# A change to a kernel

A Trainium2 kernel in raw Bass. Each change is traced through the code before it is run; then its result is given, and at the end why.

## The inputs

From the reference program:

~~~python
kernel_name = 'mk_vit_tower_cls_d2_tok_img1024_r4_e57fae'
~~~

The reference program's inputs, by name, type and shape:

~~~text
x: float32 [32, 256, 256, 1]
cls_tok: float32 [1, 1, 256]
L0_tok_Wa: float32 [1024, 1]
L0_tok_ba: float32 [1]
L0_tok_Wd1: float32 [3072, 3]
L0_tok_bd1: float32 [3]
L0_tok_Wd2: float32 [12288, 3]
L0_tok_bd2: float32 [3]
L0_tok_Wd3: float32 [49152, 3]
L0_tok_bd3: float32 [3]
L0_attn_wq: float32 [1024, 256]
L0_attn_wk: float32 [256, 256]
L0_attn_wv: float32 [256, 256]
L0_attn_wo: float32 [256, 1024]
L0_attn_q_norm_w: float32 [1024]
L0_attn_k_norm_w: float32 [256]
L0_ffn_weight: float8_e4m3fn [256, 256]
L0_ffn_weight_scale: float32 []
L0_ffn_bias: float32 [256]
L1_attn_w_qkv: float32 [768, 256]
L1_attn_w_proj: float32 [256, 256]
L1_attn_b_proj: float32 [256]
L1_attn_q_gamma: float32 [16]
L1_attn_q_beta: float32 [16]
L1_attn_k_gamma: float32 [16]
L1_attn_k_beta: float32 [16]
L1_ffn_w_gate: float32 [8, 256]
L1_ffn_w1: float32 [8, 256, 128]
L1_ffn_w2: float32 [8, 128, 256]
L1_ffn_w3: float32 [8, 256, 128]
L1_ffn_sw1: float32 [256, 256]
L1_ffn_sw2: float32 [256, 256]
L1_ffn_sw3: float32 [256, 256]
L1_ffn_expert_bias: float32 [8]
~~~

## The kernel

This version passes the check below. Parts that the changes do not touch are left out, as marked.

~~~python
from contextlib import ExitStack
import numpy as np
import concourse.bass as bass
from concourse import mybir
ALU = mybir.AluOpType
ACT = mybir.ActivationFunctionType
F32 = mybir.dt.float32
BF16 = mybir.dt.bfloat16
U8 = mybir.dt.uint8
I32 = mybir.dt.int32
AX_X = mybir.AxisListType.X
ABSMAX = bass.bass_isa.ReduceOp.absmax
P = 128
NB = 32
T = 257
TP = T + 1
C = 2
TT = 86
TILES = [(0, 86), (86, 86), (172, 85)]
H = 16
KV = 4
WINDOW = 128
NE = 8
HID = 128
NCOL = NB * 3
# ... lines 26 to 31 left out
MASKED = -1e30
SLOPES = [float(np.float32(np.float32(2.0 ** (-8.0 / H)) ** np.float32(n + 1))) for n in range(H)]
class Signal:
    def __init__(self, sem, per):
        self.sem, self.per = sem, per
    def wait(self, eng, i, k):
        eng.wait_ge(self.sem, i * self.per + k)
class Chain:
    def __init__(self, eng, sem, per, i):
        self.eng, self.sem, self.per, self.i, self.n = eng, sem, per, i, 0
    def mark(self, ins):
        self.n += 1
        ins.then_inc(self.sem, 1)
    def sync(self):
        self.eng.wait_ge(self.sem, self.i * self.per + self.n)
    def step(self, ins):
        self.mark(ins)
        self.sync()
    def end(self):
        assert self.n == self.per, (self.n, self.per)
def build_tower(nc, a, out):
    with ExitStack() as ctx:
        def sb(name, shape, dt=F32):
            return ctx.enter_context(nc.sbuf_tensor("t_" + name, shape, dt))
        def sem(name):
            return ctx.enter_context(nc.semaphore(name))
        def signal(name, per):
            return Signal(sem(name), per)
        PS = ctx.enter_context(nc.psum_tensor("PS", [P, 8, 512], F32))
        loads = []
        def table(name, shape, dt=F32):
            t = sb(name, shape, dt)
            loads.append((t, a[name]))
            return t
# ... lines 66 to 75 left out
        wp1 = table("wp1", [P, 4, 256])
        gb1 = table("gb1", [P, 4])
        wg = table("wg", [P, C, NE])
        sw13 = table("sw13", [P, C, 512])
# ... lines 80 to 85 left out
        wscale = table("wscale", [P, 10])
        ident = table("ident", [P, P])
        block16 = table("block16", [P, P])
        rotate = table("rotate", [P, P])
# ... lines 90 to 106 left out
        wmean = sb("wmean", [P, C, 32])
        img = sb("img", [P, 512])
        lohi = sb("lohi", [P, 2, 256])
        coef = sb("coef", [P, 504])
# ... lines 111 to 151 left out
        zz = sb("zz", [P, 4, T])
        osb = sb("osb", [TT, 3, 256])
        lg = sb("lg", [TT, NCOL, NE])
        tables_loaded = sem("tables_loaded")
        gates_zeroed = sem("gates_zeroed")
        dve_setup = sem("dve_setup")
        act_setup = sem("act_setup")
        image_loaded = sem("image_loaded")
        image_read = signal("image_read", 1)
        dots_ready = signal("dots_ready", 1)
        logits_summed = signal("logits_summed", 1)
# ... lines 163 to 211 left out
        probs1 = signal("probs1", H)
        pv1 = signal("pv1", 4)
        z_ready = signal("z_ready", 4)
        sums_spread = signal("sums_spread", 1)
        y1_ready = signal("y1_ready", 1)
        proj1_done = signal("proj1_done", 1)
        gates = signal("gates", 1)
        gates_kept = signal("gates_kept", 2)
        up_done = signal("up_done", 1)
        silu_exp = signal("silu_exp", 1)
        hh_ready = signal("hh_ready", 1)
        out_tok = signal("out_tok", 3)
        out_copied = signal("out_copied", 3)
        out_stored = sem("out_stored")
        dve_chain = sem("dve_chain")
        act_chain = sem("act_chain")
        def inside(host, at, shape):
            names = " ".join("abcd"[:len(shape)])
            sizes = {"abcd"[n]: shape[n] for n in range(len(shape))}
            return host[0:TT, at:at + int(np.prod(shape))].rearrange(f"p ({names}) -> p {names}", **sizes)
        qkf = qk[:, :, :].rearrange("p n t -> p (n t)")
        sqf = sq[:, :, :].rearrange("p n t -> p (n t)")
        N8 = NCOL * NE
        prob = inside(p1f, 0, [NCOL, NE])
        rt = inside(p1f, N8, [NCOL, NE])
        rk = inside(p1f, 2 * N8, [NCOL, NE])
        onehot = inside(p1f, 3 * N8, [NCOL, 2, NE])
        group = inside(p1f, 5 * N8, [NCOL, 2, NE])
        ge = inside(qkf, 0, [NCOL * 2, NE])
        g4 = inside(qkf, 2 * N8, [3, NCOL, 4])
        oh = inside(sqf, 0, [8, 64])
        ohw = inside(sqf, 512, [8, 64])
        he = inside(sqf, 1024, [8, HID])
        hs = inside(sqf, 2048, [8, HID])
        r1 = sb("r1", [TT, NCOL])
        weight = sb("weight", [TT, NCOL, 2])
        cnt = sb("cnt", [P, NE])
        offs = sb("offs", [TT, NE])
        u8sb = vx[0:NE, :, :, :].rearrange("p t g n -> p (t g n)")[:, 0:NE * 2 * HID]\
            .rearrange("p (g s n) -> p g s n", s=2, n=HID)
        ew1 = wq0
        ew3 = wo0[:, :, :].rearrange("p (c a) n -> p c (a n)", c=C)
        ew2 = biasf[:, :].bitcast(F32)[:, 0:NE * 256]\
            .rearrange("p (g n) -> p g n", g=NE)
        images_done = sem("images_done")
        experts_loaded = sem("experts_loaded")
        u64 = sb("u64", [64, 2 * HID])
        oht = p1f[0:64, 7 * N8:7 * N8 + 8 * TT]
        acct = sb("acct", [64, HID])
        accT = sb("accT", [P, 64])
        r8 = osb[0:8, 0, :]
        table_hidden = signal("table_hidden", 1)
        hidden_copied = sem("hidden_copied")
        u64_loaded = sem("u64_loaded")
        pairs_stored = sem("pairs_stored")
        pair_dram = nc.dram_tensor("pair_hidden", (NE, NE, 2, HID), F32, kind="Internal").ap()
        counts_ready = sem("counts_ready")
        counts_summed = sem("counts_summed")
        onehots_ready = signal("onehots_ready", 1)
        onehots_turned = signal("onehots_turned", 1)
        turned_copied = signal("turned_copied", 1)
        routed_up = signal("routed_up", 1)
        routed_exp = signal("routed_exp", 1)
        routed_h = signal("routed_h", 1)
        routed_added = signal("routed_added", 1)
        acc_copied = sem("acc_copied")
        acc_turned = sem("acc_turned")
        accT_ready = sem("accT_ready")
        routed_out = sem("routed_out")
        rows_loaded = sem("rows_loaded")
        rows_ready = sem("rows_ready")
        rows_stored = sem("rows_stored")
        tail_chain = sem("tail_chain")
        SETUP_DVE = 29
        SETUP_ACT = 4
        DVE_STEPS = 113
        ACT_STEPS = 6
        ROUNDS = NCOL // 4
        def wait_next(eng, count, signal):
            eng.reg_add(count, count, 1)
            eng.wait_ge(tables_loaded, 16 * len(loads))
            eng.wait_ge(signal.sem, count)
        block = ctx.enter_context(nc.Block())
        @block.sync
        def _(sp):
            for t, src in loads:
                sp.dma_start(t if isinstance(t, bass.AP) else t[:], src).then_inc(tables_loaded, 16)
            with sp.Fori(0, NB) as i:
                image_read.wait(sp, i, 0)
                sp.dma_start(img[:, :], a["x"][bass.ds(i, 1), :, :].rearrange("a p n -> (a p) n"))\
                    .then_inc(image_loaded, 16)
            sp.wait_ge(images_done, 1)
            sp.dma_start(ew1[:, :, :], a["ew1"]).then_inc(experts_loaded, 16)
            sp.dma_start(ew3, a["ew3"].rearrange("p c n -> p c n")).then_inc(experts_loaded, 16)
            sp.dma_start(ew2, a["ew2"]).then_inc(experts_loaded, 16)
            sp.wait_ge(hidden_copied, 2)
            sp.dma_start(pair_dram, u8sb).then_inc(pairs_stored, 16)
            sp.wait_ge(pairs_stored, 16)
            sp.dma_start(u64[:, :], pair_dram.rearrange("e g s n -> (e g) (s n)")).then_inc(u64_loaded, 16)
            sp.wait_ge(out_stored, 32 * NB)
            sp.dma_start(r8, out[NB - 1, 0:8, :]).then_inc(rows_loaded, 16)
            sp.wait_ge(rows_ready, 1)
            sp.dma_start(out[NB - 1, 0:8, :], r8).then_inc(rows_stored, 16)
            sp.wait_ge(rows_stored, 16)
        @block.gpsimd
        def _(pool):
            n_ln = pool.alloc_register("n_ln")
            pool.reg_mov(n_ln, 0)
            with pool.Fori(0, NB) as i:
                wait_next(pool, n_ln, ln_done[1])
                pool.partition_all_reduce(amax[:, :, :], xn[:, :, :], P, ABSMAX).then_inc(absmax_done.sem, 1)
        @block.tensor
        def _(pe):
            def mm(o, l, r, start=True, stop=True, loose=False):
                return pe.matmul(o, l, r, start=start, stop=stop, skip_group_check=loose)
            pe.wait_ge(tables_loaded, 16 * len(loads))
            pe.wait_ge(dve_setup, SETUP_DVE)
            pe.wait_ge(act_setup, SETUP_ACT)
            n_rec = pe.alloc_register("n_rec")
            pe.reg_mov(n_rec, 0)
            with pe.Fori(0, NB) as i:
                def layernorm(n, src):
                    h_ready.wait(pe, i, n + 1)
                    for c in range(C):
                        m = mm(PS[:, 6, 0:T], ones256[:, :], src[:, c, :], c == 0, c == C - 1)
                    m.then_inc(ln_mean.sem, 1)
                    ln_squared.wait(pe, i, n + 1)
                    for c in range(C):
                        m = mm(PS[:, 7, 0:T], ones256[:, :], csq[:, c, :], c == 0, c == C - 1)
                    m.then_inc(ln_var.sem, 1)
                    ln_done[n].wait(pe, i, 1)
                dots_ready.wait(pe, i, 1)
                mm(PS[:, 0, 0:10], ones[:, :], dots[:, :]).then_inc(logits_summed.sem, 1)
                wait_next(pe, n_rec, rec_ready)
                for r in range(8):
                    m = pe.transpose(PS[0:64, 1 + r // 4, (r % 4) * P:(r % 4 + 1) * P],
                                     rec[:, 168 + 64 * r:168 + 64 * (r + 1)], ident[:, :])
                m.then_inc(rec_turned.sem, 1)
                layernorm(0, h0)
                for n in range(12):
                    w, j = (wq0, n) if n < 8 else (wk0, n - 8)
                    if n >= 6:
                        qk0_copied.wait(pe, i, n - 5)
                    for c in range(C):
                        m = mm(PS[:, n % 6, 0:T], w[:, c, j * P:(j + 1) * P], xn[:, c, :], c == 0, c == C - 1)
                    m.then_inc(qk0_proj.sem, 1)
                for t, (t0, tn) in enumerate(TILES):
                    qk0_copied.wait(pe, i, 7 + t)
                    for c in range(C):
                        m = mm(PS[0:tn, t, 0:256], xn[:, c, t0:t0 + tn], wv0[:, c, :], c == 0, c == C - 1)
                    m.then_inc(v0_proj.sem, 1)
                qk0_squared.wait(pe, i, 12)
                for n in range(12):
                    first, last = n in (0, 8), n in (7, 11)
                    m = mm(PS[:, 6 + n // 8, 0:T], (ones1024 if n < 8 else ones512)[:, :], sq[:, n, :], first, last)
                m.then_inc(qk0_sums.sem, 1)
                qk0_bf16.wait(pe, i, 2)
                v0_ready.wait(pe, i, 3)
                for h in range(H):
                    half, j, g = slice(64 * (h % 2), 64 * (h % 2) + 64), h // 2, h // 4
                    if h >= 4:
                        rowmax0.wait(pe, i, h - 3)
                    for (t0, tn), (k0, kn), kc in zip(TILES, KR0, KC0):
                        m = mm(PS[0:tn, h % 4, kc:kc + kn], qkb[half, j, t0:t0 + tn],
                               qkb[half, 8 + g, k0:k0 + kn])
                    m.then_inc(rough0.sem, 1)
                rowmax0.wait(pe, i, H)
                for t, (t0, tn) in enumerate(TILES):
                    m = pe.transpose(PS[0:H, 6, t0:t0 + tn], mtok[0:tn, t, :], ident[0:tn, 0:tn])
                m.then_inc(max0_turned.sem, 1)
                shift0_ready.wait(pe, i, 1)
                def score0(h):
                    half, j, g = slice(64 * (h % 2), 64 * (h % 2) + 64), h // 2, h // 4
                    if h >= 3:
                        biased0.wait(pe, i, h - 2)
                    for t in range(3):
                        (q0, qn), c0 = QR0[t], QC0[t]
                        mm(PS[0:TT, h % 3, c0:c0 + qn], qk[half, 8 + g, t * TT:(t + 1) * TT],
                           qk[half, j, q0:q0 + qn], True, False)
                        m = mm(PS[0:TT, h % 3, c0:c0 + qn], pick[:, h, :], shift[:, q0:q0 + qn], False, True)
                    m.then_inc(scores0.sem, 1)
                score0(0)
                score0(1)
                for h in range(H):
                    probs0.wait(pe, i, h + 1)
                    if h >= 3:
                        y0_ready.wait(pe, i, h - 2)
                    lo = 64 if h % 2 == 0 else 0
# ... lines 400 to 445 left out
                for t, (t0, tn) in enumerate(TILES):
                    m = pe.transpose(PS[0:H, 6, t0:t0 + tn], mtok[0:tn, t, :], ident[0:tn, 0:tn])
                m.then_inc(max1_turned.sem, 1)
                shift1_ready.wait(pe, i, 1)
                def score1(h):
                    c, r, par = h // 8, 32 * (h % 8 // 2), h % 2
                    if h >= 2:
                        probs1.wait(pe, i, h - 1)
                    for t in range(3):
                        bank = 3 * (h % 2) + t
                        mm(PS[0:TT, bank, 0:T], k1[r:r + 32, par, c, t * TT:(t + 1) * TT],
                           qr[r:r + 32, c, :], True, False)
                        m = mm(PS[0:TT, bank, 0:T], pick[:, h, :], shift[:, :], False, True)
                    m.then_inc(scores1.sem, 1)
                def context1(g):
                    probs1.wait(pe, i, 4 * g + 4)
                    if g >= 2:
                        z_ready.wait(pe, i, g - 1)
                    for t, (_, tn) in enumerate(TILES):
                        for k in range(4):
                            h = 4 * g + k
                            m = mm(PS[32 * k:32 * k + 32, 6 + g % 2, 0:T], v1x[0:tn, t, h, :],
                                   pr1[0:tn, h % 8, t, :], t == 0, t == 2)
                    m.then_inc(pv1.sem, 1)
                for h in range(H):
                    score1(h)
                    if h % 4 == 1 and h > 4:
                        context1(h // 4 - 1)
                context1(3)
                z_ready.wait(pe, i, 4)
                for n in range(4):
                    m = mm(PS[:, n, 0:T], spread[:, :], zz[:, n, :])
                m.then_inc(sums_spread.sem, 1)
                y1_ready.wait(pe, i, 1)
                for c in range(C):
                    for n in range(4):
                        m = mm(PS[:, 4 + c, 0:T], wp1[:, n, c * P:(c + 1) * P], zz[:, n, :], n == 0, n == 3)
                m.then_inc(proj1_done.sem, 1)
                layernorm(3, h3)
                for t, (t0, tn) in enumerate(TILES):
                    for c in range(C):
                        m = mm(PS[0:tn, 0, t * NE:(t + 1) * NE], xn[:, c, t0:t0 + tn], wg[:, c, :],
                               c == 0, c == C - 1)
                m.then_inc(gates.sem, 1)
                for n in range(4):
                    for c in range(C):
                        m = mm(PS[:, 1 + n, 0:T], sw13[:, c, n * P:(n + 1) * P], xn[:, c, :], c == 0, c == C - 1)
                m.then_inc(up_done.sem, 1)
                hh_ready.wait(pe, i, 1)
                for t, (t0, tn) in enumerate(TILES):
                    o = PS[0:tn, 5 + t, 0:256]
                    mm(o, cen[:, 0, t0:t0 + tn], sw2[:, 0, :], True, False, loose=True)
                    mm(o, cen[:, 1, t0:t0 + tn], sw2[:, 1, :], False, False, loose=True)
                    for c in range(C):
                        m = mm(PS[0:tn, 5 + t, c * P:(c + 1) * P], h3[:, c, t0:t0 + tn], ident[:, :],
                               False, c == C - 1, loose=True)
                    m.then_inc(out_tok.sem, 1)
                gates_kept.wait(pe, i, 2)
                out_copied.wait(pe, i, 3)
                m = None
            pe.transpose(PS[0:64, 0, 0:P], ident[:, 0:64], ident[:, :]).then_inc(images_done, 1)
            pe.wait_ge(experts_loaded, 48)
            for s, w in enumerate((ew1, ew3)):
                for b in range(2):
                    for c in range(C):
                        m = mm(PS[0:8, 2 * s + b, 0:512], xn[:, c, 0:8], w[:, c, 512 * b:512 * (b + 1)],
                               c == 0, c == C - 1)
            m.then_inc(table_hidden.sem, 1)
            pe.wait_ge(counts_ready, 1)
            mm(PS[:, 4, 0:NE], ones[0:TT, :], cnt[0:TT, :]).then_inc(counts_summed, 1)
            pe.wait_ge(u64_loaded, 16)
            pe.wait_ge(hidden_copied, 2)
            n_onehots = pe.alloc_register("n_onehots")
            pe.reg_mov(n_onehots, 0)
            with pe.Fori(0, ROUNDS) as r:
                wait_next(pe, n_onehots, onehots_ready)
                for n in range(8):
                    m = pe.transpose(PS[0:64, 4 + n // 4, (n % 4) * TT:(n % 4 + 1) * TT], ohw[:, n, :],
                                     ident[0:TT, 0:TT])
                m.then_inc(onehots_turned.sem, 1)
                turned_copied.wait(pe, r, 1)
                for n in range(8):
                    m = mm(PS[0:TT, n // 2, 256 * (n % 2):256 * (n % 2) + 256], oht[:, n * TT:(n + 1) * TT],
                           u64[:, :])
                m.then_inc(routed_up.sem, 1)
                routed_h.wait(pe, r, 1)
                for n in range(8):
                    m = mm(PS[0:64, 6, 0:HID], oh[:, n, :], hs[:, n, :], n == 0, n == 7)
                m.then_inc(routed_added.sem, 1)
            pe.wait_ge(acc_copied, ROUNDS + 1)
            pe.transpose(PS[:, 4, 0:64], acct[:, :], ident[0:64, 0:64]).then_inc(acc_turned, 1)
            pe.wait_ge(accT_ready, 1)
            turned = accT[:, :].rearrange("p (e g) -> p g e", g=NE)
            for g in range(NE):
                m = mm(PS[0:8, 5, 0:256], turned[:, g, :], ew2[:, g, :], g == 0, g == NE - 1)
            m.then_inc(routed_out, 1)
        @block.scalar
        def _(act):
            A = nc.scalar.activation
            act.wait_ge(tables_loaded, 16 * len(loads))
            A(h0[:, :, 0:1], clst[:, :].rearrange("p (c a) -> p c a", a=1), ACT.Copy).then_inc(act_setup, 1)
            A(gb1[:, 0:1], gb1[:, 0:1], ACT.Copy, scale=0.25).then_inc(act_setup, 1)
            A(gb1[:, 2:3], gb1[:, 2:3], ACT.Copy, scale=0.25).then_inc(act_setup, 1)
            A(qkw0[:, 0:8], qkw0[:, 0:8], ACT.Copy, scale=0.125).then_inc(act_setup, 1)
            act.wait_ge(act_setup, SETUP_ACT)
            act.wait_ge(dve_setup, SETUP_DVE)
            with act.Fori(0, NB) as i:
                ch = Chain(act, act_chain, ACT_STEPS, i)
                def layernorm(n):
                    ln_centred.wait(act, i, n + 1)
                    A(csq[:, :, :], cen[:, :, :], ACT.Square).then_inc(ln_squared.sem, 1)
                    ln_var.wait(act, i, n + 1)
                    ch.step(A(rs[:, 0, :], PS[:, 7, 0:T], ACT.Ln, bias=eps[:, 0:1]))
                    A(rs[:, 0, :], rs[:, 0, :], ACT.Exp, scale=-0.5).then_inc(ln_guess.sem, 1)
                logits_shifted.wait(act, i, 1)
                A(e10[:, :], z10[:, :], ACT.Exp).then_inc(weights_exp.sem, 1)
                layernorm(0)
                for n in range(12):
                    qk0_copied.wait(act, i, n + 1)
                    A(sq[:, n, :], qk[:, n, 0:T], ACT.Square).then_inc(qk0_squared.sem, 1)
                for t, (_, tn) in enumerate(TILES):
                    v0_proj.wait(act, i, t + 1)
                    A(vx[0:tn, t, :, 64:128], PS[0:tn, t, 0:256].rearrange("p (g d) -> p g d", g=KV), ACT.Copy)\
                        .then_inc(v0_ready.sem, 1)
                qk0_sums.wait(act, i, 1)
                ch.step(A(rs[:, 0:2, :], PS[:, 6:8, 0:T], ACT.Ln, bias=eps[:, 1:2]))
                A(rs[:, 0:2, :], rs[:, 0:2, :], ACT.Exp, scale=-0.5).then_inc(qk0_guess.sem, 1)
                qk0_ready.wait(act, i, 8)
                A(qkb[:, 0:8, :], qk[:, 0:8, 0:T], ACT.Copy).then_inc(qk0_bf16.sem, 1)
                qk0_ready.wait(act, i, 12)
                A(qkb[:, 8:12, :], qk[:, 8:12, 0:T], ACT.Copy).then_inc(qk0_bf16.sem, 1)
                max0_turned.wait(act, i, 1)
                A(shift[0:H, :], PS[0:H, 6, 0:T], ACT.Copy, scale=-1.0).then_inc(shift0_ready.sem, 1)
                for h in range(H):
                    biased0.wait(act, i, h + 1)
                    if h >= 3:
                        pv0.wait(act, i, h - 2)
                    A(pr0[:, h % 3, :], pre[:, h % 2, :], ACT.Exp).then_inc(probs0.sem, 1)
                layernorm(1)
                layernorm(2)
                qk1_proj.wait(act, i, 1)
                A(sq[:, 0:4, :], PS[:, 0:4, 0:T], ACT.Square).then_inc(qk1_squared.sem, 1)
                qk1_var.wait(act, i, 1)
                ch.step(A(rs[:, :, :], PS[:, 4:8, 0:T], ACT.Ln, bias=eps[:, 1:2]))
                A(rs[:, :, :], rs[:, :, :], ACT.Exp, scale=-0.5).then_inc(qk1_guess.sem, 1)
                qk1_normed.wait(act, i, 1)
                for n in range(2):
                    A(u1[:, 2 * n:2 * n + 2, :], u1[:, 2 * n:2 * n + 2, :], ACT.Identity,
                      bias=gb1[:, 2 + n:3 + n]).then_inc(qk1_beta.sem, 1)
                for t, (_, tn) in enumerate(TILES):
                    v1_proj.wait(act, i, t + 1)
                    A(v1x[0:tn, t, :, 0:16], PS[0:tn, 4 + t, 0:256].rearrange("p (h d) -> p h d", h=H), ACT.Copy)\
                        .then_inc(v1_ready.sem, 1)
                rope_done.wait(act, i, 1)
                A(q1b[:, :, 0:T], qr[:, 0:2, :], ACT.Copy).then_inc(k1_ready.sem, 1)
                for par in range(2):
                    A(k1b[:, par, :, :], qr[:, 2:4, :], ACT.Copy, scale=parity[:, par:par + 1])\
                        .then_inc(k1_ready.sem, 1)
                    A(k1[:, par, :, 0:T], qr[:, 2:4, :], ACT.Copy, scale=parity[:, par:par + 1])\
                        .then_inc(k1_ready.sem, 1)
                max1_turned.wait(act, i, 1)
                A(shift[0:H, :], PS[0:H, 6, 0:T], ACT.Copy, scale=-1.0).then_inc(shift1_ready.sem, 1)
                for h in range(H):
                    scores1.wait(act, i, h + 1)
                    if h >= 8:
                        pv1.wait(act, i, h // 4 - 1)
                    A(pr1[0:TT, h % 8, :, :], PS[0:TT, 3 * (h % 2):3 * (h % 2) + 3, 0:T], ACT.Exp)\
                        .then_inc(probs1.sem, 1)
                    if h % 4 == 2 and h > 4:
                        g = h // 4 - 1
                        pv1.wait(act, i, g + 1)
                        A(zz[:, g, :], PS[:, 6 + g % 2, 0:T], ACT.Copy).then_inc(z_ready.sem, 1)
                pv1.wait(act, i, 4)
                A(zz[:, 3, :], PS[:, 7, 0:T], ACT.Copy).then_inc(z_ready.sem, 1)
                layernorm(3)
                up_done.wait(act, i, 1)
                A(csq[:, :, :], PS[:, 1:3, 0:T], ACT.Exp, scale=-1.0).then_inc(silu_exp.sem, 1)
                act.wait_ge(out_stored, i * 32)
                for t, (_, tn) in enumerate(TILES):
                    out_tok.wait(act, i, t + 1)
                    A(osb[0:tn, t, :], PS[0:tn, 5 + t, 0:256], ACT.Copy).then_inc(out_copied.sem, 1)
                out_copied.wait(act, i, 3)
                o = out[bass.ds(i, 1), :, :]
                act.dma_start(o[:, 0:2 * TT, :].rearrange("a (t p) d -> p (a t) d", p=TT), osb[:, 0:2, :])\
                    .then_inc(out_stored, 16)
                act.dma_start(o[:, 2 * TT:T, :].rearrange("a p d -> p (a d)"), osb[0:85, 2, :])\
                    .then_inc(out_stored, 16)
                ch.end()
            table_hidden.wait(act, 0, 1)
            for s in range(2):
                A(u8sb[:, :, s, :], PS[0:8, 2 * s:2 * s + 2, :].rearrange("p b (g n) -> p (b g) n", n=HID),
                  ACT.Copy).then_inc(hidden_copied, 1)
            logits_shifted.wait(act, NB, 1)
            A(prob[:, :, :], rt[:, :, :], ACT.Exp).then_inc(weights_exp.sem, 1)
            with act.Fori(0, ROUNDS) as r:
                routed_up.wait(act, r, 1)
                A(he[:, :, :], PS[0:TT, 0:4, :].rearrange("p b (n s d) -> p (b n) s d", n=2, s=2)[:, :, 0, :],
                  ACT.Exp, scale=-1.0).then_inc(routed_exp.sem, 1)
        @block.vector
        def _(dve):
            V = nc.vector
            n_setup = [0]
            def setup(ins):
                n_setup[0] += 1
                ins.then_inc(dve_setup, 1)
            def settled():
                dve.wait_ge(dve_setup, n_setup[0])
            setup(V.memset(ones[:, :], 1.0))
            setup(V.memset(ones256[:, :], 1.0 / 256))
            setup(V.memset(ones1024[:, :], 1.0 / 1024))
            setup(V.memset(ones512[:, :], 1.0 / 512))
            setup(V.memset(eps[:, 0:1], 1e-5))
            setup(V.memset(eps[:, 1:2], 1e-6))
            setup(V.memset(vx[:, :, :, :], 0.0))
            setup(V.memset(v1x[:, :, :, :], 1.0))
            setup(V.memset(shift[:, :], 0.0))
            setup(V.memset(qk[:, :, T:TP], 0.0))
            setup(V.memset(k1[:, :, :, T:TP], 0.0))
            setup(V.memset(q1b[:, :, T:TP], 0.0))
            setup(V.memset(lg[:, :, :], 0.0))
            settled()
            setup(V.memset(vx[:, :, :, 0:64], 1.0))
            setup(V.memset(vx[:, :, :, 128:192], 1.0))
            dve.wait_ge(tables_loaded, 16 * len(loads))
            w8x = [sq[:, 2 * n:2 * n + 2, 0:256] for n in range(4)]
            w8i, w8m, w8f, w8g = w8x[0].bitcast(I32), w8x[1].bitcast(I32), w8x[2], w8x[3]
            setup(V.tensor_copy(w8i[:, :, :], w8[:, :, :]))
            settled()
            setup(V.tensor_scalar(w8m[:, :, :], w8i[:, :, :], 127, None, ALU.bitwise_and))
            settled()
            setup(V.tensor_scalar(w8i[:, :, :], w8i[:, :, :], 128, 24, ALU.bitwise_and, ALU.logical_shift_left))
            setup(V.tensor_copy(w8f[:, :, :], w8m[:, :, :]))
            settled()
            setup(V.tensor_scalar(w8m[:, :, :], w8m[:, :, :], 20, None, ALU.logical_shift_left))
            setup(V.tensor_scalar(w8f[:, :, :], w8f[:, :, :], 8.0, 2.0 ** -9, ALU.min, ALU.mult))
            settled()
            setup(V.tensor_scalar(w8g[:, :, :], w8m[:, :, :].bitcast(F32), 2.0 ** 120, None, ALU.mult))
            settled()
            setup(V.tensor_tensor(w8f[:, :, :], w8f[:, :, :], w8g[:, :, :], op=ALU.max))
            settled()
            setup(V.tensor_tensor(w8m[:, :, :], w8f[:, :, :].bitcast(I32), w8i[:, :, :], op=ALU.bitwise_or))
            settled()
            setup(V.tensor_copy(w8b[:, :, :], w8m[:, :, :].bitcast(F32)))
            wh = wqk1[:, :, :].rearrange("p c (h d) -> p c h d", d=16)
            setup(V.tensor_reduce(wmean[:, :, :], wh, axis=AX_X, op=ALU.add))
            settled()
            setup(V.tensor_scalar(wmean[:, :, :], wmean[:, :, :], 1.0 / 16, None, ALU.mult))
            settled()
            for c in range(C):
                setup(V.tensor_tensor(wh[:, c], wh[:, c],
                                      wmean[:, c, :].unsqueeze(2).broadcast_to([P, 32, 16]), op=ALU.subtract))
            assert n_setup[0] == SETUP_DVE, n_setup
            settled()
            dve.wait_ge(act_setup, SETUP_ACT)
            def over(row, n):
                return row.unsqueeze(1).broadcast_to([P, n, T])
            n_rough = dve.alloc_register("n_rough")
            dve.reg_mov(n_rough, 0)
            with dve.Fori(0, NB) as i:
                ch = Chain(dve, dve_chain, DVE_STEPS, i)
                def newton(n, sums, which, last):
                    ch.step(V.scalar_tensor_tensor(nt[:, 0:n, :], sums, eps[:, which:which + 1], rs[:, 0:n, :],
                                                   ALU.add, ALU.mult))
                    ch.step(V.scalar_tensor_tensor(nt[:, 0:n, :], nt[:, 0:n, :], -0.5, rs[:, 0:n, :],
                                                   ALU.mult, ALU.mult))
                    ch.step(V.scalar_tensor_tensor(rs[:, 0:n, :], nt[:, 0:n, :], 1.5, rs[:, 0:n, :],
                                                   ALU.add, ALU.mult))
                def layernorm(n, src, done):
                    ln_mean.wait(dve, i, n + 1)
                    V.tensor_tensor(cen[:, :, :], src[:, :, :], over(PS[:, 6, 0:T], C), op=ALU.subtract)\
                        .then_inc(ln_centred.sem, 1)
                    ln_guess.wait(dve, i, n + 1)
                    newton(1, PS[:, 7:8, 0:T], 0, None)
                    V.tensor_tensor(xn[:, :, :], cen[:, :, :], over(rs[:, 0, :], C), op=ALU.mult)\
                        .then_inc(done.sem, 1)
                dve.wait_ge(image_loaded, i * 16 + 16)
                x0 = img[:, :]
                rows = 8
                for lev in range(3):
                    n = [128, 32, 8][lev]
                    half = rows // 2
                    v = x0.rearrange("p (n e) -> p n e", e=2)
                    lo, hi = lohi[:, 0, 0:2 * n], lohi[:, 1, 0:2 * n]
                    ch.mark(V.tensor_tensor(lo, v[:, :, 0], v[:, :, 1], op=ALU.add))
                    sub = V.tensor_tensor(hi, v[:, :, 0], v[:, :, 1], op=ALU.subtract)
                    if lev == 0:
                        sub.then_inc(image_read.sem, 1)
                        ch.sync()
                        image_read.wait(dve, i, 1)
                    else:
                        ch.step(sub)
                    c0 = [0, 384, 480][lev]
                    a0 = [0, 128, 160][lev]
                    lo = lo.rearrange("p (r e n) -> p r e n", r=half, e=2)
                    hi = hi.rearrange("p (r e n) -> p r e n", r=half, e=2)
                    def sub_of(t, at):
                        return t[:, at:at + n].rearrange("p (r n) -> p r n", r=half)
                    ch.mark(V.tensor_tensor(sub_of(avg, a0), lo[:, :, 0], lo[:, :, 1], op=ALU.add))
                    ch.mark(V.tensor_tensor(sub_of(coef, c0), lo[:, :, 0], lo[:, :, 1], op=ALU.subtract))
                    ch.mark(V.tensor_tensor(sub_of(coef, c0 + n), hi[:, :, 0], hi[:, :, 1], op=ALU.add))
                    ch.step(V.tensor_tensor(sub_of(coef, c0 + 2 * n), hi[:, :, 0], hi[:, :, 1], op=ALU.subtract))
                    x0 = avg[:, a0:a0 + n]
                    rows = half
                for k, (c0, n) in enumerate([(480, 24), (384, 96), (0, 384)]):
                    for o in range(3):
                        ch.step(V.tensor_tensor_reduce(
                            out=dotx[:, 0:n], in0=coef[:, c0:c0 + n], in1=wdet[:, o, c0:c0 + n], scale=1.0,
                            scalar=0.0, op0=ALU.mult, op1=ALU.add, accum_out=dots[:, 3 * k + o:3 * k + o + 1]))
                V.tensor_tensor_reduce(out=dotx[:, 0:8], in0=avg[:, 160:168], in1=wdet[:, 0, 504:512], scale=1.0,
                                       scalar=0.0, op0=ALU.mult, op1=ALU.add, accum_out=dots[:, 9:10])\
                    .then_inc(dots_ready.sem, 1)
                logits_summed.wait(dve, i, 1)
                ch.step(V.tensor_tensor(z10[:, :], PS[:, 0, 0:10], dscale[:, :], op=ALU.mult))
                ch.step(V.tensor_tensor(z10[:, :], z10[:, :], dbias[:, :], op=ALU.add))
                z9 = z10[:, 0:9].rearrange("p (l o) -> p l o", o=3)
                ch.mark(V.tensor_reduce(mx3[:, :], z9, axis=AX_X, op=ALU.max))
                ch.step(V.tensor_scalar(z10[:, 9:10], z10[:, 9:10], -1.0, None, ALU.mult))
                V.tensor_tensor(z9, z9, mx3[:, :].unsqueeze(2).broadcast_to([P, 3, 3]), op=ALU.subtract)\
                    .then_inc(logits_shifted.sem, 1)
                weights_exp.wait(dve, i, 1)
                e9 = e10[:, 0:9].rearrange("p (l o) -> p l o", o=3)
                ch.mark(V.tensor_reduce(s4[:, 0:3], e9, axis=AX_X, op=ALU.add))
                ch.step(V.tensor_scalar(s4[:, 3:4], e10[:, 9:10], 1.0, None, ALU.add))
                ch.step(V.reciprocal(s4[:, :], s4[:, :]))
                ch.mark(V.tensor_copy(e10[:, 9:10], s4[:, 3:4]))
                ch.step(V.tensor_tensor(e9, e9, s4[:, 0:3].unsqueeze(2).broadcast_to([P, 3, 3]), op=ALU.mult))
                ch.step(V.tensor_tensor(w10[:, 0, :], e10[:, :], wscale[:, :], op=ALU.mult))
                ch.step(V.tensor_scalar(w10[:, 1, :], w10[:, 0, :], -1.0, None, ALU.mult))
                ch.step(V.tensor_scalar(rec[:, 0:8], avg[:, 160:168], w10[:, 0, 9:10], None, ALU.mult))
                for k, (c0, n, rows, at) in enumerate([(480, 8, 1, 0), (384, 32, 2, 8), (0, 128, 4, 40)]):
                    cur = rec[:, at:at + n].rearrange("p (r n) -> p r n", r=rows)
                    def band(s):
                        return coef[:, c0 + s * n:c0 + (s + 1) * n].rearrange("p (r n) -> p r n", r=rows)
                    lo = syn[:, 0, 0:2 * n].rearrange("p (r e n) -> p r e n", r=rows, e=2)
                    hi = syn[:, 1, 0:2 * n].rearrange("p (r e n) -> p r e n", r=rows, e=2)
                    tv = syn[:, 2, 0:n].rearrange("p (r n) -> p r n", r=rows)
                    ch.mark(V.tensor_scalar(tv, band(1), w10[:, 0, 3 * k + 1:3 * k + 2], None, ALU.mult))
                    for s in range(2):
                        ch.mark(V.scalar_tensor_tensor(lo[:, :, s], band(0), w10[:, s, 3 * k:3 * k + 1], cur,
                                                       ALU.mult, ALU.add))
                    ch.sync()
                    for s in range(2):
                        ch.mark(V.scalar_tensor_tensor(hi[:, :, s], band(2), w10[:, s, 3 * k + 2:3 * k + 3], tv,
                                                       ALU.mult, ALU.add))
                    ch.sync()
                    o = rec[:, at + n:at + 5 * n].rearrange("p (n e) -> p n e", e=2)
                    ch.mark(V.tensor_tensor(o[:, :, 0], syn[:, 0, 0:2 * n], syn[:, 1, 0:2 * n], op=ALU.add))
                    odd = V.tensor_tensor(o[:, :, 1], syn[:, 0, 0:2 * n], syn[:, 1, 0:2 * n], op=ALU.subtract)
                    if k < 2:
                        ch.step(odd)
                    else:
                        odd.then_inc(rec_ready.sem, 1)
                rec_turned.wait(dve, i, 1)
                for cg in range(4):
                    src = PS[0:64, 1:3, :].rearrange("p b (r q n) -> p b r q n", r=4, q=4)[:, :, :, cg, :]
                    dst = h0[64 * (cg % 2):64 * (cg % 2) + 64, cg // 2, 1:T]\
                        .rearrange("p (n b r) -> p b r n", b=2, r=4)
                    cp = V.tensor_copy(dst, src)
                    if cg < 3:
                        ch.mark(cp)
                    else:
                        cp.then_inc(h_ready.sem, 1)
                layernorm(0, h0, ln_done[0])
                for n in range(12):
                    qk0_proj.wait(dve, i, n + 1)
                    V.tensor_copy(qk[:, n, 0:T], PS[:, n % 6, 0:T]).then_inc(qk0_copied.sem, 1)
                qk0_guess.wait(dve, i, 1)
                newton(2, PS[:, 6:8, 0:T], 1, None)
                qk0_squared.wait(dve, i, 12)
                for n in range(12):
                    V.scalar_tensor_tensor(qk[:, n, 0:T], qk[:, n, 0:T], qkw0[:, n:n + 1], rs[:, n // 8, :],
                                           ALU.mult, ALU.mult).then_inc(qk0_ready.sem, 1)
                for h in range(H):
                    wait_next(dve, n_rough, rough0)
                    for t, ((_, tn), (_, kn), kc) in enumerate(zip(TILES, KR0, KC0)):
                        o = PS[0:tn, h % 4, kc:kc + kn]
                        m = V.tensor_tensor_reduce(out=o, in0=o, in1=biasq[0:tn, h, kc:kc + kn], scale=1.0,
# ... lines 823 to 825 left out
                def normalise0(h):
                    pv0.wait(dve, i, h + 1)
                    v0, s0 = (0, 64) if h % 2 == 0 else (64, 0)
                    b = 3 + h % 3
                    ch.step(V.reciprocal(rr[v0:v0 + 64, :], PS[s0:s0 + 64, b, 0:T]))
                    V.tensor_tensor(y0[v0:v0 + 64, h // 2, :], PS[v0:v0 + 64, b, 0:T], rr[v0:v0 + 64, :],
                                    op=ALU.mult).then_inc(y0_ready.sem, 1)
# ... lines 833 to 863 left out
                for n in range(2):
                    ch.mark(V.tensor_scalar(u1[:, 2 * n:2 * n + 2, :], PS[:, 2 * n:2 * n + 2, 0:T],
                                            gb1[:, n:n + 1], None, ALU.mult))
                qk1_guess.wait(dve, i, 1)
                newton(4, PS[:, 4:8, 0:T], 1, None)
# ... lines 869 to 897 left out
            def mark(ins):
                steps[0] += 1
                ins.then_inc(tail_chain, 1)
            def step(ins):
                mark(ins)
                dve.wait_ge(tail_chain, steps[0])
            def per_expert(x):
                return x.unsqueeze(2).broadcast_to([TT, NCOL, NE])
            gates_kept.wait(dve, NB - 1, 2)
            step(V.tensor_reduce(r1[:, :], lg[:, :, :], axis=AX_X, op=ALU.max))
            V.tensor_tensor(rt[:, :, :], lg[:, :, :], per_expert(r1[:, :]), op=ALU.subtract)\
                .then_inc(logits_shifted.sem, 1)
            weights_exp.wait(dve, NB, 1)
            step(V.tensor_reduce(r1[:, :], prob[:, :, :], axis=AX_X, op=ALU.add))
            step(V.reciprocal(r1[:, :], r1[:, :]))
# ... lines 913 to 919 left out
            def rank(score, count, scratch, width):
                for k in range(width):
                    for lo, hi, op in ((0, k, ALU.is_gt), (k + 1, width, ALU.is_ge)):
                        if lo < hi:
                            rival = score[:, :, k:k + 1].broadcast_to([TT, NCOL, hi - lo])
                            step(V.tensor_tensor(scratch[:, :, lo:hi], rival, score[:, :, lo:hi], op=op))
                            step(V.tensor_tensor(count[:, :, lo:hi], count[:, :, lo:hi], scratch[:, :, lo:hi],
                                                 op=ALU.add))
# ... lines 928 to 956 left out
            ONES = onehot[:, :, :, :].rearrange("p n s e -> p (n s) e")
            WGT = weight[:, :, :].rearrange("p n s -> p (n s)")
# ... lines 959 to 988 left out
def tables():
    import ml_dtypes
    k = np.arange(P)
    t = {"ident": np.eye(P, dtype=np.float32)}
    t["block16"] = (k[:, None] // 16 == k[None, :] // 16).astype(np.float32) / 16
    rot = np.zeros((P, P), np.float32)
# ... lines 995 to 1022 left out
    p, col = np.arange(TT)[:, None], np.arange(NCOL)[None, :]
    token = (NB - 1 - col // 3) * T + (col % 3) * TT + p
    t["pos"] = np.stack([2 * token, 2 * token + 1], -1).astype(np.float32)
    t["valid"] = ((col % 3) * TT + p < T).astype(np.float32)
    level = np.array([8, 8, 8, 4, 4, 4, 2, 2, 2, 8], np.float32)
    t["dscale"] = np.tile(1 / level, (P, 1)).astype(np.float32)
    t["wscale"] = np.tile(1 / level ** 2, (P, 1)).astype(np.float32)
    return t
def blocks(x, rows, cols):
    lead = x.shape[:-2]
    n = len(lead)
    y = x.reshape(*lead, 32, rows, 4, cols)
    return y.transpose(*range(n), n + 2, n, n + 1, n + 3).reshape(*lead, P, rows * cols)
def halves(w):
    return w.reshape(C, P, -1).transpose(1, 0, 2)
def layout(d):
# ... lines 1039 to 1056 left out
    r["gb1"] = np.stack([np.tile(d["L1_attn_" + n], 8) for n in ("q_gamma", "k_gamma", "q_beta", "k_beta")], 1)
# ... lines 1058 to 1063 left out
    r["ebias"] = np.tile(d["L1_ffn_expert_bias"][None], (P, 1))
# ... lines 1065 to 1073 left out
    r["dbias"] = np.tile(bias[None], (P, 1))
    return r
def kernel(**inputs):
# ... lines 1077 to 1082 left out
    aps = {k: nc.dram_tensor(f"in_{k}", arrays[f"in_{k}"].shape, mybir.dt.from_np(arrays[f"in_{k}"].dtype),
                             kind="ExternalInput").ap() for k in data}
    out = nc.dram_tensor("out_tokens", (NB, T, 256), F32, kind="ExternalOutput").ap()
# ... lines 1086 to 1089 left out
~~~

## The check

Each version is built for the chip and then run in the instruction-level simulator with its race detector on. The run must end, and the outputs must be finite and agree with the reference within bounds. A version can fail by a data race, a semaphore race, a deadlock, NaN or inf, wrong values, a read of memory that it has not written, or a refusal by the build. The simulator fills memory that was never written with NaN and refuses most reads of bytes that still belong to an earlier tile.

## Change 1, to the kernel above

~~~diff
--- before.py
+++ after.py
@@ -297,7 +297,7 @@
             for t, src in loads:
                 sp.dma_start(t if isinstance(t, bass.AP) else t[:], src).then_inc(tables_loaded, 16)
             with sp.Fori(0, NB) as i:
-                image_read.wait(sp, i, 0)
+                image_read.wait(sp, i, 1)
                 sp.dma_start(img[:, :], a["x"][bass.ds(i, 1), :, :].rearrange("a p n -> (a p) n"))\
                     .then_inc(image_loaded, 16)
             sp.wait_ge(images_done, 1)
@@ -308,7 +308,7 @@
             sp.dma_start(pair_dram, u8sb).then_inc(pairs_stored, 16)
             sp.wait_ge(pairs_stored, 16)
             sp.dma_start(u64[:, :], pair_dram.rearrange("e g s n -> (e g) (s n)")).then_inc(u64_loaded, 16)
-            sp.wait_ge(out_stored, 32 * NB)
+            sp.wait_ge(out_stored, 32 * NB + 32)
             sp.dma_start(r8, out[NB - 1, 0:8, :]).then_inc(rows_loaded, 16)
             sp.wait_ge(rows_ready, 1)
             sp.dma_start(out[NB - 1, 0:8, :], r8).then_inc(rows_stored, 16)
@@ -544,6 +544,7 @@
             A = nc.scalar.activation
             act.wait_ge(tables_loaded, 16 * len(loads))
             A(h0[:, :, 0:1], clst[:, :].rearrange("p (c a) -> p c a", a=1), ACT.Copy).then_inc(act_setup, 1)
+            A(osb[0:1, 0, 0:4], gb1[0:1, :], ACT.Copy).then_inc(out_stored, 32)
             A(gb1[:, 0:1], gb1[:, 0:1], ACT.Copy, scale=0.25).then_inc(act_setup, 1)
             A(gb1[:, 2:3], gb1[:, 2:3], ACT.Copy, scale=0.25).then_inc(act_setup, 1)
             A(qkw0[:, 0:8], qkw0[:, 0:8], ACT.Copy, scale=0.125).then_inc(act_setup, 1)
@@ -620,7 +621,7 @@
                 layernorm(3)
                 up_done.wait(act, i, 1)
                 A(csq[:, :, :], PS[:, 1:3, 0:T], ACT.Exp, scale=-1.0).then_inc(silu_exp.sem, 1)
-                act.wait_ge(out_stored, i * 32)
+                act.wait_ge(out_stored, i * 32 + 32)
                 for t, (_, tn) in enumerate(TILES):
                     out_tok.wait(act, i, t + 1)
                     A(osb[0:tn, t, :], PS[0:tn, 5 + t, 0:256], ACT.Copy).then_inc(out_copied.sem, 1)
@@ -650,6 +651,7 @@
                 ins.then_inc(dve_setup, 1)
             def settled():
                 dve.wait_ge(dve_setup, n_setup[0])
+            V.memset(img[:, :], 0.0).then_inc(image_read.sem, 1)
             setup(V.memset(ones[:, :], 1.0))
             setup(V.memset(ones256[:, :], 1.0 / 256))
             setup(V.memset(ones1024[:, :], 1.0 / 1024))
@@ -731,7 +733,7 @@
                     if lev == 0:
                         sub.then_inc(image_read.sem, 1)
                         ch.sync()
-                        image_read.wait(dve, i, 1)
+                        image_read.wait(dve, i, 2)
                     else:
                         ch.step(sub)
                     c0 = [0, 384, 480][lev]
~~~

### Trace

1. The diff, hunk by hunk.
   - (a) SP's image loop waits `image_read.wait(sp, i, 1)` in place of 0. This touches semaphore `image_read` and buffer `img`.
   - (b) SP's tail waits `out_stored` at `32 * NB + 32`, before the read of `out` into `r8`.
   - (c) ACT setup gains a Copy of `gb1[0:1, :]` (1 x 4, fp32) into `osb[0:1, 0, 0:4]`, adding 32 to `out_stored`.
   - (d) ACT's wait before the `osb` copies becomes `i * 32 + 32`.
   - (e) DVE gains a first memset of `img`, adding 1 to `image_read`.
   - (f) DVE's level-0 wait becomes `image_read.wait(dve, i, 2)`.

2. Hunks (a), (e), (f): does the count still close? `image_read` has per = 1.
   - Trip 0: SP needs 1, and the memset supplies it. The DMA fills `img`, `image_loaded` reaches 16, and DVE passes `i * 16 + 16`. The `sub` raises `image_read` to 2, and DVE waits for 0 + 2.
   - Trip 1: SP needs 2, which only that `sub` can supply.
   - Trip 16: SP needs 17, the memset plus sixteen subs; DVE then waits for 18.
   - Trip 31: SP needs 32 and DVE waits for 33.

   No cycle arises, because the memset stands at the head of the DVE queue with no wait before it.

3. Can a different increment meet one of those waits? Sub i runs only after image i has landed, and that DMA follows SP's wait for i + 1. Each increment therefore has one possible position. The `img` memset is also ordered before the first DMA write by SP's wait for 1. DVE reads `img` only after `image_loaded`. The memset does not pass through `setup`, so the 29 asserted against `SETUP_DVE` is unchanged.

4. Hunks (b), (c), (d): values of `out_stored`. The primer gives 32.
   - Trip 0 waits for 32, then two stores add 16 each, giving 64.
   - Trip 1 waits for 64; trip 16 waits for 544.
   - Trip 31 waits for 1024, and its stores give 1056.

   SP's tail waits for 32 * 32 + 32 = 1056, so it needs every store. With the old 1024 it would have passed before the last image's stores; the added 32 closes that.

5. Can a partial DMA count stand in for the primer? ACT issues a trip's stores only after the wait in (d). At trip 0 no store exists before that wait. At trip i the full 32 + 32i is everything issued so far, so no intermediate count reaches it. Both stores of a trip must complete in full.

6. Is 32 on a compute instruction legal, on a semaphore that DMAs also raise? The Trainium skill's key constraints give compute semaphores a step of 1. Its DMA page advises a dedicated semaphore that is zero at the first DMA use, with waits at multiples of 16. Here the value is 32 at the first store. Every wait stays a multiple of 16 and the primer is complete before the first store is issued, so the arithmetic is unharmed. The skill does not say that the builder refuses a larger compute step or a mixed semaphore. The printed lines do not close this question, and a refusal by the build remains possible.

7. The primer's operands. `gb1` is a loaded table of shape [P, 4], and ACT waits for all of `tables_loaded` first. `osb` is [TT, 3, 256], so row 0, tile 0, columns 0 to 3 is in bounds. Input and output are each 1 x 4 fp32 in SBUF, with start partition 0, which ACT may read and write.

8. The primer's neighbours. The next Copies rewrite `gb1[:, 0:1]` and `gb1[:, 2:3]` with no wait. Could they overwrite what the primer reads? This is a write after a read on one engine; the PSUM page calls ScalarE's queue strict FIFO. The later, pipelined instruction writes after the earlier one has taken its four input values, and no later instruction depends on a value that could be stale. The skill gives no explicit same-engine guarantee for this order, so a small doubt remains.

9. `osb` afterwards. The trip 0 Copy overwrites the primed bytes only after `out_stored` reaches 32, which is the primer's own completion. The store then reads real tokens after `out_copied.wait(act, i, 3)`. `r8` aliases the same rows but is loaded only after 1056. The primed values reach no output.

10. Weighing. All counts shift consistently, no order is lost and the results keep their values. The riskiest new access is the primer's write to `osb`, closed by `act.wait_ge(out_stored, i * 32 + 32)`. The main remaining risk is a build refusal of the 32-step increment on a shared DMA semaphore, then the unsynchronised rewrite of `gb1`. The forecast is a pass, with moderate confidence.

Verdict before the run: it passes the check (chance of passing: 60 in 100).

### Result

The version failed with a data race.

~~~text
RaceCondition: Single-core race (core 0)
WRITE(t_gb1) without proper synchronization with prior op READ(t_gb1) which is Activation instruction #2, but this WRITE is only synchronized with Activation instructions through #0.
Prior Instruction I-956 : ACT Activation out=[dt.float32@t_osb_set:[[768, 1], [1, 4]]] in=[dt.float32@t_gb1_set:[[4, 1], [1, 4]], 0, 1, 0] func=ActivationFunctionType.Copy  update:S[out_stored]+=32
Current Instruction I-957 : ACT Activation out=[dt.float32@t_gb1_set:[[4, 128], [1, 1]]] in=[dt.float32@t_gb1_set:[[4, 128], [1, 1]], 0, 0.25, 0] func=ActivationFunctionType.Copy  update:S[act_setup]++1
~~~

## Trying a fix

The message sets two ACT Copies against each other. The prior one, I-956, is the primer: it reads `gb1[0:1, :]`, all four columns, into `osb` and adds 32 to `out_stored`. The current one, I-957, rewrites `gb1[:, 0:1]` in place with scale 0.25, so the two share partition 0, column 0. The primer is Activation instruction #2, while the rewrite is synchronized only through #0: no wait stands between them. Step 8 saw this pair but took queue order as enough. The rewrite of `gb1[:, 2:3]` meets the same read. The primer line set it off. A repair that keeps the primer's operands and place must order both rewrites after the primer's completion. A wait for its own 32 does that and keeps the primer's operands and place; another source table would also do, but would rest on left-out lines.

~~~diff
--- before.py
+++ after.py
@@ -546,4 +546,5 @@
             A(h0[:, :, 0:1], clst[:, :].rearrange("p (c a) -> p c a", a=1), ACT.Copy).then_inc(act_setup, 1)
             A(osb[0:1, 0, 0:4], gb1[0:1, :], ACT.Copy).then_inc(out_stored, 32)
+            act.wait_ge(out_stored, 32)
             A(gb1[:, 0:1], gb1[:, 0:1], ACT.Copy, scale=0.25).then_inc(act_setup, 1)
             A(gb1[:, 2:3], gb1[:, 2:3], ACT.Copy, scale=0.25).then_inc(act_setup, 1)
~~~

With the wait, ACT starts neither rewrite of `gb1` until the primer has completed, so both are ordered after its read. The primer alone supplies the 32, and every store is issued later, so the wait can neither block for good nor be met by another increment. No count changes: trip 31 still ends at 1056. What remains is a fault the first one hid, in the mixed use of `out_stored` or the shifted `image_read`; both counts close, so a pass is likely. Chance of passing: 88 in 100.

The patched version passed the check.

The run confirms that waiting for the primer's own 32 closes the reported race, and that the check accepts the shifted counts on `out_stored` and `image_read`. It was not run on a chip. The patch cures the fault for the check and keeps every part of the change. It also orders the scaling Copy on `qkw0` after the primer, which that Copy did not need. The one wait also covers `gb1[:, 2:3]`; the printed lines show no other place to mend.

## Why change 1 failed

The rule comes from the message: an ACT instruction's write must be synchronized with an earlier ACT instruction's read of the same bytes, even though both are on one engine. Before the change no printed line read `gb1` ahead of its two scaling Copies, and each of the two reads only the column that it rewrites.

On a chip even a late read would alter only primer values in `osb`, which are overwritten before any store, so the results would survive.

On a chip. Only the checker objects to this; by the code and the pages no harm to the result on a chip follows (not run).

The trace in hindsight. Step 8 went wrong. It asked the right question, "Could they overwrite what the primer reads?", and then let "The later, pipelined instruction writes after the earlier one has taken its four input values" stand with only "a small doubt". The check does not take that order from the queue.

The printed code showed what it takes: in the DVE setup, `V.tensor_copy(w8f[:, :, :], w8m[:, :, :])` reads `w8m`, and `settled()` stands before the shift that rewrites `w8m` on the same engine.

Step 10 ranked a build refusal of the 32-step increment above the `gb1` rewrite. Its "no order is lost" holds for the old accesses, but it passes over the order that the primer's new read of `gb1` needed. It was wrong that the riskiest new access is the primer's write to `osb`, since step 9 had already shown that write to be ordered. The patched version keeps that increment and the mixed semaphore, so the check accepts both; that settles nothing about a chip. The counts in steps 2 to 5 hold.

To carry over. When an instruction is inserted ahead of others on the same engine, compare its read range with what the later instructions write. Where the two overlap, require a wait or an explicit drain that orders the write after the read has completed: this checker does not take ACT queue order as ordering a write after a read.
